# A change to a kernel

A Trainium2 kernel in Tile for eight cores. Each change is traced through the code before it is run; then its result is given, and at the end why.

## The inputs

From the reference program:

~~~python
kernel_name = 'mk_conv_seq_d2_conv_nchw512_r4_034d18'
~~~

The reference program's inputs, by name, type and shape, before any split over the cores:

~~~text
x: bfloat16 [32, 128, 32, 32]
L0_conv_W_theta: bfloat16 [64, 128]
L0_conv_b_theta: bfloat16 [64]
L0_conv_W_phi: bfloat16 [64, 128]
L0_conv_b_phi: bfloat16 [64]
L0_conv_W_fuse: bfloat16 [128, 128]
L0_conv_b_fuse: bfloat16 [128]
L1_conv_gn_w: bfloat16 [128]
L1_conv_gn_b: bfloat16 [128]
L1_conv_q_w: bfloat16 [128, 128]
L1_conv_q_b: bfloat16 [128]
L1_conv_k_w: bfloat16 [128, 128]
L1_conv_k_b: bfloat16 [128]
L1_conv_v_w: bfloat16 [128, 128]
L1_conv_v_b: bfloat16 [128]
L1_conv_p_w: bfloat16 [128, 128]
L1_conv_p_b: bfloat16 [128]
~~~

## The kernel

This version passes the check below.

~~~python
import numpy as np
import concourse.bass as bass
import concourse.tile as tile
from concourse import mybir
from concourse.libnrt import get_dma_mask_from_physical
from concourse.replica_groups import logical_to_physical_core_id
BF = mybir.dt.bfloat16
F32 = mybir.dt.float32
ALU = mybir.AluOpType
ACTF = mybir.ActivationFunctionType
ET = mybir.EngineType
N_CORES = 8
NIMG = 4
C = 128
HW = 1024
NK = HW // 128
EPS = 1e-5
GROUPS = [(0, 3), (3, 3), (6, 2)]
NHALF = 3
LAST_GROUPS = [(0, 2), (2, 2), (4, 1), (5, 1), (6, 1), (7, 1)]
ASIDE = [(0, 1, 2)] * 5 + [(0, 1), (), ()]
CHUNKS = {3: 2, 2: 4, 1: 8}
def steps_of(groups):
    return [(g, k, CHUNKS[n]) for g, (_, n) in enumerate(groups) for k in range(0, NK, CHUNKS[n])]
SUM_LO, SUM_HI = 2.0 ** -80, 2.0 ** 80
def input_shard_spec():
    return {"x": (("core_a", "core_b", "hbm"), None, None, None)}
def kernel(tc: tile.TileContext, ins: dict, outs: list) -> None:
    nc = tc.nc
    x = ins["x"]
    out = outs[0]
    xv = x.rearrange("n c h w -> n c (h w)")
    ov = out.rearrange("n c h w -> c n (h w)")
    with (
        tc.tile_pool(name="const", bufs=1) as cp,
        tc.tile_pool(name="xp", bufs=1) as xp,
        tc.tile_pool(name="work", bufs=2) as wp,
        tc.tile_pool(name="pp", bufs=4) as pp,
        tc.tile_pool(name="small", bufs=4) as sp,
        tc.tile_pool(name="turn", bufs=4) as tp,
        tc.psum_pool(name="ps_s", bufs=2) as ps_s,
        tc.psum_pool(name="ps_o", bufs=2) as ps_o,
        tc.psum_pool(name="ps_m", bufs=2) as ps_m,
    ):
        xs = [xp.tile([C, HW], BF, name=f"x{i}") for i in range(NIMG)]
        def ld(eng, name, shape, src):
            t = cp.tile(shape, BF, name=name)
            eng.dma_start(out=t[:], in_=src)
            return t
        col = lambda ap: ap.rearrange("(p o) -> p o", o=1)
        w_th = ld(nc.sync, "w_th", [64, C], ins["L0_conv_W_theta"][:, :])
        w_ph = ld(nc.sync, "w_ph", [64, C], ins["L0_conv_W_phi"][:, :])
        nc.sync.dma_start(out=xs[0][:, 0:512], in_=xv[0][:, 0:512])
        w_fu = ld(nc.sync, "w_fu", [C, C], ins["L0_conv_W_fuse"][:, :])
        nc.sync.dma_start(out=xs[0][:, 512:HW], in_=xv[0][:, 512:HW])
        warm = cp.tile([C, 512], BF, name="warm")
        nc.vector.memset(warm[:], 0.0)
        ident = cp.tile([C, C], BF, name="ident")
        nc.vector.memset(ident[:], 1.0)
        nc.gpsimd.affine_select(out=ident[:], in_=ident[:], compare_op=ALU.is_equal, fill=0.0,
                                base=0, pattern=[[-1, C]], channel_multiplier=1)
        b_th = ld(nc.gpsimd, "b_th", [64, 1], col(ins["L0_conv_b_theta"]))
        b_fu = ld(nc.gpsimd, "b_fu", [C, 1], col(ins["L0_conv_b_fuse"]))
        nc.sync.dma_start(out=xs[1][:], in_=xv[1])
        w_q = ld(nc.sync, "w_q", [C, C], ins["L1_conv_q_w"][:, :])
        w_k = ld(nc.sync, "w_k", [C, C], ins["L1_conv_k_w"][:, :])
        w_v = ld(nc.sync, "w_v", [C, C], ins["L1_conv_v_w"][:, :])
        w_p = ld(nc.gpsimd, "w_p", [C, C], ins["L1_conv_p_w"][:, :])
        gn_w = ld(nc.gpsimd, "gn_w", [C, 1], col(ins["L1_conv_gn_w"]))
        gn_b = ld(nc.gpsimd, "gn_b", [C, 1], col(ins["L1_conv_gn_b"]))
        q_b = ld(nc.gpsimd, "q_b", [C, 1], col(ins["L1_conv_q_b"]))
        v_b = ld(nc.gpsimd, "v_b", [C, 1], col(ins["L1_conv_v_b"]))
        p_b = ld(nc.gpsimd, "p_b", [C, 1], col(ins["L1_conv_p_b"]))
        for i in range(2, NIMG):
            nc.sync.dma_start(out=xs[i][:], in_=xv[i])
        gmat = cp.tile([C, C // 4, 4], F32, name="gmat")
        nc.vector.memset(gmat[:], 0.25)
        nc.gpsimd.affine_select(out=gmat[:], in_=gmat[:], compare_op=ALU.is_ge, fill=0.0,
                                base=0, pattern=[[-4, C // 4], [0, 4]], channel_multiplier=1)
        nc.gpsimd.affine_select(out=gmat[:], in_=gmat[:], compare_op=ALU.is_ge, fill=0.0,
                                base=3, pattern=[[4, C // 4], [0, 4]], channel_multiplier=-1)
        gmatb = cp.tile([C, C], BF, name="gmatb")
        vts = []
        for i in range(3):
            vt = cp.tile([C, NK, C + 1], BF, name=f"vt{i}")
            nc.vector.memset(vt[:, :, C:C + 1], 1.0)
            vts.append(vt)
        ones = cp.tile([C, 1], BF, name="ones")
        nc.vector.memset(ones[:], 1.0)
        mhalf = cp.tile([C, 1], F32, name="mhalf")
        nc.vector.memset(mhalf[:], -0.5)
        gnw_f = cp.tile([C, 1], F32, name="gnw_f")
        gnb_f = cp.tile([C, 1], F32, name="gnb_f")
        bfu_f = cp.tile([C, 1], F32, name="bfu_f")
        def mm(o, l, r, start=True, stop=True, **k):
            return nc.tensor.matmul(o, l, r, start=start, stop=stop, **k)
        def misc(shape, dt=F32):
            return ps_m.tile(shape, dt, name="misc")
        wps = ps_o.tile([C, 512], F32, name="o")
        def busy(n):
            for _ in range(n):
                mm(wps[:, 0:256], warm[:, 0:C], warm[:, 0:256])
        def combined(wl, wr, nm):
            ps = misc([C, C])
            mm(ps[:], wl[:], wr[:])
            t = cp.tile([C, C], BF, name=nm)
            nc.vector.tensor_copy(out=t[:], in_=ps[:])
            return t
        def combined_bias(w, b, nm, add=None):
            ps = misc([C, 1])
            mm(ps[:], w[:], b[:])
            t = cp.tile([C, 1], F32, name=nm)
            if add is None:
                nc.vector.tensor_copy(out=t[:], in_=ps[:])
            else:
                nc.vector.tensor_tensor(out=t[:], in0=ps[:], in1=add[:], op=ALU.add)
            return t
        def transposed(w, nm):
            ps = misc([C, C], BF)
            nc.tensor.transpose(ps[:], w[:], ident[:])
            t = cp.tile([C, C], BF, name=nm)
            nc.vector.tensor_copy(out=t[:], in_=ps[:])
            return t
        L0 = {}
        L1 = {}
        def l1_weights():
            nc.gpsimd.tensor_copy(out=gmatb[:], in_=gmat[:].rearrange("p a b -> p (a b)"))
            for d, b in ((bfu_f, b_fu), (gnw_f, gn_w), (gnb_f, gn_b)):
                nc.gpsimd.tensor_copy(out=d[:], in_=b[:])
            L1.update(at=combined(w_q, w_k, "at1"), scale=float(C) ** -0.5)
            yield
            L1.update(ab=combined_bias(w_k, q_b, "ab1"))
            wpT = transposed(w_p, "wpT")
            yield
            L1.update(wv=combined(w_v, wpT, "wv1"), bo=combined_bias(wpT, v_b, "bo1", add=p_b))
            yield
        vcnt = [0]
        recips = cp.tile([C, 2 * NIMG, NK], F32, name="recips")
        class Unit:
            def __init__(self, L, layer, i):
                self.L, self.layer, self.i = L, layer, i
                self.groups = LAST_GROUPS if layer == 1 and i == NIMG - 1 else GROUPS
                self.steps = steps_of(self.groups)
                self.vt = vts[vcnt[0] % 3]
                self.n = vcnt[0]
                self.aside = ASIDE[self.n]
                vcnt[0] += 1
                self.P, self.O, self.T = {}, {}, {}
            def begin(self, src, resid, res):
                self.src, self.resid, self.res = src, resid, res
                if self.layer == 0:
                    self.st = sp.tile([C, len(self.groups), 6], F32, name="st")
                self.y = wp.tile([C, HW], BF, name="y", bufs=2)
                self.on = wp.tile([C, NK, C], BF, name="on", bufs=2)
            def queries(self, g):
                q0, n = GROUPS[g]
                v = self.src[:, q0 * 128:(q0 + n) * 128]
                if g in self.aside:
                    return v.rearrange("p (a q i) -> p q a i", a=4, q=n)
                return v.rearrange("p (q a i) -> p q a i", a=4, q=n)
            def prep_y(self, g):
                q0, n = GROUPS[g]
                sl = slice(q0 * 128, (q0 + n) * 128)
                ps = misc([C, n * 128])
                mm(ps[:], self.L["at"][:], self.queries(g))
                nc.vector.tensor_scalar(out=self.y[:, sl], in0=ps[:],
                                        scalar1=self.L["ab"][:, 0:1], scalar2=None, op0=ALU.add)
            def prep_v(self, h):
                ps = misc([C, 4, C])
                for j in range(4):
                    k = 4 * h + j
                    mm(ps[:, j, :], self.src[:, k * 128:(k + 1) * 128], self.L["wv"][:])
                nc.vector.tensor_copy(out=self.vt[:, 4 * h:4 * h + 4, 0:C], in_=ps[:])
            def first_y(self):
                w, e = 256, GROUPS[0][1] * 128
                s0, s1 = (ps_s.tile([C, 2, 512], F32, name="s") for _ in range(2))
                v = self.queries(0)
                mm(s0[:, 0, 0:w], self.L["at"][:], v[:, 0:2])
                mm(s1[:, 0, 0:e - w], self.L["at"][:], v[:, 2:3])
                nc.scalar.activation(self.y[:, 0:w], s0[:, 0, 0:w], ACTF.Identity, bias=self.L["ab"][:, 0:1])
                nc.vector.tensor_scalar(out=self.y[:, w:e], in0=s1[:, 0, 0:e - w],
                                        scalar1=self.L["ab"][:, 0:1], scalar2=None, op0=ALU.add)
            def first_v(self, h):
                ps = misc([C, 2, C])
                for j in range(2):
                    k = 2 * h + j
                    mm(ps[:, j, :], self.src[:, k * 128:(k + 1) * 128], self.L["wv"][:])
                nc.vector.tensor_copy(out=self.vt[:, 2 * h:2 * h + 2, 0:C], in_=ps[:])
            def first_scores(self):
                w = GROUPS[0][1] * 128
                p = pp.tile([C, 2, w], BF, name="p")
                for k in range(2):
                    s = ps_s.tile([C, 2, 512], F32, name="s")[:, 0, 0:w] if k else ps_o.tile([C, w], F32, name="o")[:]
                    mm(s, self.src[:, k * 128:(k + 1) * 128], self.y[:, 0:w])
                    nc.scalar.activation(p[:, k], s, ACTF.Exp, scale=self.L["scale"])
                    self.first_v(k)
                self.P[0] = p
            def scores(self, st):
                g, k0, kn = self.steps[st]
                q0, n = self.groups[g]
                w = n * 128
                s = ps_s.tile([C, 2, 512], F32, name="s")
                for j in range(kn):
                    k = k0 + j
                    o = s[:, j // (kn // 2), (j % (kn // 2)) * w:(j % (kn // 2) + 1) * w]
                    mm(o, self.src[:, k * 128:(k + 1) * 128], self.y[:, q0 * 128:q0 * 128 + w])
                p = pp.tile([C, kn, w], BF, name="p")
                sv = s[:, :, 0:w] if kn == 2 else s[:].rearrange("p a (b w) -> p (a b) w", w=w)
                nc.scalar.activation(p[:], sv, ACTF.Exp, scale=self.L["scale"])
                self.P[st] = p
            def av(self, st, within=None):
                g, k0, kn = self.steps[st]
                q0, n = self.groups[g]
                if k0 == 0:
                    self.O[g] = ps_o.tile([C, n, C + 1], F32, name="o")
                p, o = self.P.pop(st), self.O[g]
                for j in range(kn):
                    k = k0 + j
                    for q in range(n):
                        mm(o[:, q, :], p[:, j, q * 128:(q + 1) * 128], self.vt[:, k, :],
                           start=(k == 0 and q == 0), stop=(k == NK - 1), skip_group_check=True)
                    if within and j == kn * 3 // 4 - 1:
                        within()
                if k0 + kn == NK:
                    self.norm(g)
            def last(self, st, late):
                g, k0, kn = self.steps[st]
                p = self.P.pop(st)
                s = ps_s.tile([C, 2, 512], F32, name="s")
                self.O[g] = o = s[:, 0:1, 0:C + 1]
                for k in range(kn):
                    mm(o[:, 0, :], p[:, k, :], self.vt[:, k, :], start=(k == 0), stop=(k == kn - 1))
                    if k == 1:
                        late()
                self.norm(g)
            def norm(self, g):
                q0, n = self.groups[g]
                o = self.O.pop(g)
                r = recips[:, self.n, q0:q0 + n]
                nc.vector.reciprocal(out=r, in_=o[:, :, C])
                if self.groups is LAST_GROUPS and g >= len(self.groups) - 2:
                    nc.scalar.activation(self.on[:, q0, :], o[:, 0, 0:C], ACTF.Identity, scale=r)
                    return
                nc.vector.tensor_tensor(
                    out=self.on[:, q0:q0 + n, :], in0=o[:, :, 0:C],
                    in1=r.unsqueeze(2).to_broadcast([C, n, C]), op=ALU.mult)
            def turn(self, g):
                q0, n = self.groups[g]
                w = 32 * n
                t = tp.tile([C, 4, w], BF, name="t")
                nc.vector.transpose(t[:].rearrange("p b (q i) -> p q b i", q=n),
                                    self.on[:, q0:q0 + n, :].rearrange("p q (b j) -> p q b j", b=4))
                scr = nc.dram_tensor(f"turn{self.n}_{g}", [C, 4, w], BF, kind="Internal")
                nc.sync.dma_start(out=scr[:, :, :], in_=t[:])
                self.T[g] = scr
            def back(self, g):
                scr = self.T[g]
                q0, n = self.groups[g]
                w = 32 * n
                d = tp.tile([C, 4, w], BF, name="d")
                for b in range(4):
                    nc.sync.dma_start(out=d[32 * b:32 * b + 32], in_=scr[:, b, :].rearrange("(a j) r -> j a r", a=4))
                rb = tp.tile([C, 4 * w], F32, name="rb")
                nc.gpsimd.tensor_tensor(out=rb[:], in0=self.resid[:, q0 * 128:(q0 + n) * 128],
                                        in1=self.L["bo"][:, 0:1].to_broadcast([C, 4 * w]), op=ALU.add)
                self.T[g] = d, rb
            def add(self, g):
                d, rb = self.T.pop(g)
                nc.gpsimd.tensor_tensor(out=self.res(g), in0=d[:].rearrange("p a r -> p (a r)"), in1=rb[:],
                                        op=ALU.add)
            def stats(self, g):
                nc.vector.bn_stats(out=self.st[:, g, :], in_=self.res(g))
            def post(self, g):
                q0, n = self.groups[g]
                sl = slice(q0 * 128, (q0 + n) * 128)
                t = misc([C, n * 128], BF)
                for q in range(n):
                    nc.tensor.transpose(t[:, q * 128:(q + 1) * 128], self.on[:, q0 + q, :], ident[:])
                nc.vector.scalar_tensor_tensor(
                    out=self.res(g), in0=t[:], scalar=self.L["bo"][:, 0:1], in1=self.resid[:, sl],
                    op0=ALU.add, op1=ALU.add)
                if self.layer == 0:
                    self.stats(g)
        def group_norm(x1, st, split=False):
            mv = sp.tile([C, 3], F32, name="mv")
            nc.vector.bn_aggr(out=mv[:, 0:2], in_=st[:])
            nc.vector.tensor_scalar(out=mv[:, 2:3], in0=mv[:, 0:1], scalar1=-1.0, scalar2=None, op0=ALU.mult)
            nc.vector.scalar_tensor_tensor(out=mv[:, 1:2], in0=mv[:, 0:1], scalar=mv[:, 0:1],
                                           in1=mv[:, 1:2], op0=ALU.mult, op1=ALU.add)
            if split:
                parts = sp.tile([C, 3, 3], BF, name="parts")
                nc.vector.tensor_copy(out=parts[:, 0, :], in_=mv[:])
                yield
                rest = sp.tile([C, 3], F32, name="rest")
                nc.vector.tensor_tensor(out=rest[:], in0=mv[:], in1=parts[:, 0, :], op=ALU.subtract)
                nc.vector.tensor_copy(out=parts[:, 1, :], in_=rest[:])
                yield
                nc.vector.tensor_tensor(out=parts[:, 2, :], in0=rest[:], in1=parts[:, 1, :], op=ALU.subtract)
            yield
            g = sp.tile([C, 3], F32, name="g")
            if split:
                ps = misc([C, 3, 3])
                mm(ps[:], gmatb[:], parts[:])
                yield
                nc.vector.tensor_reduce(out=g[:], in_=ps[:].rearrange("p s c -> p c s"), op=ALU.add,
                                        axis=mybir.AxisListType.X)
            else:
                ps = misc([C, 3])
                mm(ps[:], gmat[:].rearrange("p a b -> p (a b)"), mv[:])
                yield
                nc.vector.tensor_copy(out=g[:], in_=ps[:])
            var = sp.tile([C, 1], F32, name="var")
            nc.vector.scalar_tensor_tensor(out=var[:], in0=g[:, 0:1], scalar=g[:, 2:3],
                                           in1=g[:, 1:2], op0=ALU.mult, op1=ALU.add)
            rs = sp.tile([C, 1], F32, name="rs")
            nc.vector.tensor_scalar(out=var[:], in0=var[:], scalar1=0.0, scalar2=EPS, op0=ALU.max, op1=ALU.add)
            nc.gpsimd.tensor_tensor(out=rs[:], in0=var[:], in1=mhalf[:], op=ALU.pow)
            yield
            a = sp.tile([C, 1], F32, name="a")
            nc.vector.tensor_tensor(out=a[:], in0=rs[:], in1=gnw_f[:], op=ALU.mult)
            nb = sp.tile([C, 1], F32, name="nb")
            nc.vector.scalar_tensor_tensor(out=nb[:], in0=g[:, 0:1], scalar=a[:, 0:1],
                                           in1=gnb_f[:], op0=ALU.mult, op1=ALU.subtract)
            h = wp.tile([C, HW], BF, name="h")
            nc.vector.tensor_scalar(out=h[:], in0=x1[:], scalar1=a[:, 0:1], scalar2=nb[:, 0:1],
                                    op0=ALU.mult, op1=ALU.subtract)
            yield h
        x1s = [xp.tile([C, HW], BF, name=f"x1_{i}") for i in range(NIMG)]
        PIECES = [(i, q0 * 128, n * 128) for i in range(NIMG - 1) for q0, n in GROUPS]
        PIECES += [(NIMG - 1, q0 * 128, 256) for q0 in range(0, NK, 2)]
        HALVED = range(len(PIECES) - NHALF, len(PIECES))
        gather = [xp.tile([C, N_CORES, w], BF, name=f"ga{j}") for j, (_, _, w) in enumerate(PIECES)]
        flag = cp.tile([1, 1], F32, name="flag")
        flags = cp.tile([1, N_CORES, 1], F32, name="flags")
        def check_sums():
            f = sp.tile([C, 2 * NIMG * NK], F32, name="f")
            ok = sp.tile([C, 2 * NIMG * NK], BF, name="ok")
            rv = recips[:].rearrange("p u q -> p (u q)")
            nc.vector.tensor_scalar(out=f[:], in0=rv, scalar1=1.0 / SUM_HI, scalar2=None, op0=ALU.is_ge)
            nc.vector.scalar_tensor_tensor(out=ok[:], in0=rv, scalar=1.0 / SUM_LO, in1=f[:],
                                           op0=ALU.is_le, op1=ALU.mult)
            return ok
        def count(ok):
            ps = misc([1, 2 * NIMG * NK])
            mm(ps[:], ones[:], ok[:])
            nc.vector.tensor_reduce(out=flag[:], in_=ps[:], op=ALU.min, axis=mybir.AxisListType.X)
        with tc.manual_schedule(engines={ET.PE, ET.DVE, ET.Activation, ET.Pool, ET.SP}), \
             tc.collective(replica_groups=[list(range(N_CORES))],
                           shared_outs=[g[:] for g in gather] + [flags[:]], sems=len(PIECES) + NHALF + 2) as cc:
            FAR = {p: len(PIECES) + j for j, p in enumerate(HALVED)}
            LOCAL, FLAG = len(PIECES) + NHALF, len(PIECES) + NHALF + 1
            LATE = len(PIECES) - 2
            def part(t):
                return lambda g: t[:, GROUPS[g][0] * 128:(GROUPS[g][0] + GROUPS[g][1]) * 128]
            def own(u):
                def at(g):
                    q0, n = u.groups[g]
                    for piece, (pi, c0, w) in enumerate(PIECES):
                        if pi == u.i and c0 <= q0 * 128 < c0 + w:
                            return gather[piece][:, 0, q0 * 128 - c0:(q0 + n) * 128 - c0]
                return at
            def send(piece):
                now = len(GROUPS) <= piece < LATE
                for arm in tc.SwitchCoreId([ET.Pool, ET.SP] if now else [ET.Pool]):
                    rank, base, dst, masks = routes(arm)
                    if rank == 0:
                        cc.wait_entry_barrier(synchronizes=[gather[piece][:, 1:8, :]])
                        if now:
                            store(piece, masks)
                    else:
                        far = rank >= 4 and piece in FAR
                        cc.remote_dma(gather[piece][:, rank, :], gather[piece][:, 0, :],
                                      remote_sem=cc.sems[FAR[piece] if far else piece],
                                      pid=dst % 8, routing_id=arm.pa.rid,
                                      dma_engine_mask=masks[rank], local_sem=cc.sems[LOCAL])
            def routes(arm):
                rank = arm.logical % 8
                base = arm.logical - rank
                node = arm.pa.node_id
                dst = logical_to_physical_core_id(base, node)
                masks = {r: get_dma_mask_from_physical(logical_to_physical_core_id(base + r, node), dst)
                         for r in range(1, 8)}
                return rank, base, dst, masks
            def store(piece, masks):
                i, c0, w = PIECES[piece]
                halves = [(piece, 0, 4), (FAR[piece], 4, 8)] if piece in FAR else [(piece, 0, 8)]
                for sem, r0, r1 in halves:
                    first = max(r0, 1)
                    total = sum(masks[r].bit_count() for r in range(first, r1))
                    cc.wait_inc(cc.sems[sem], total, acquire=[gather[piece][:, first:r1, :]])
                    nc.sync.dma_start(out=ov.rearrange("c (r i) f -> c r i f", r=8)[:, r0:r1, i, c0:c0 + w],
                                      in_=gather[piece][:, r0:r1, :])
            def stores(piece):
                for arm in tc.SwitchCoreId([ET.Pool, ET.SP]):
                    rank, base, dst, masks = routes(arm)
                    if rank == 0:
                        store(piece, masks)
            def finish():
                for arm in tc.SwitchCoreId([ET.Pool, ET.SP]):
                    rank, base, dst, masks = routes(arm)
                    if rank == 0:
                        for piece in range(LATE, len(PIECES)):
                            store(piece, masks)
                    else:
                        cc.wait_inc(cc.sems[LOCAL], len(PIECES) * masks[rank].bit_count(),
                                    acquire_for_writing=[g[:, 0, :] for g in gather], block_collective=True)
            def deliver(u, g):
                q0, n = u.groups[g]
                for piece, (pi, c0, w) in enumerate(PIECES):
                    if pi == u.i and c0 <= q0 * 128 < c0 + w:
                        if (q0 + n) * 128 == c0 + w:
                            send(piece)
                            return piece
            order = [(0, 0), (0, 1), (0, 2), (1, 0), (0, 3), (1, 1), (1, 2), (1, 3)]
            l0 = {}
            def begin(u, h=None):
                if u.layer == 0:
                    u.begin(xs[u.i], xs[u.i], part(x1s[u.i]))
                    l0[u.i] = u
                else:
                    u.begin(h, x1s[u.i], own(u))
            gns, normed = {}, {}
            def norm(u, k, split=False):
                if k == 0:
                    gns[u.i] = group_norm(x1s[u.i], l0[u.i].st, split)
                h = next(gns[u.i])
                if k == 5:
                    normed[u.i] = h
            def plan(n):
                at, after = ({st: [] for st in range(len(units[n].steps))} for _ in range(2))
                inside = {}
                u = units[n]
                if n == 0:
                    w = l1_weights()
                    for st in (2, 3, 4):
                        at[st].append(lambda: next(w))
                else:
                    at[0].append(lambda: u.prep_v(1))
                    at[2 if n > 0 else 3].append(lambda: u.prep_y(2))
                if n + 1 < len(units):
                    nx = units[n + 1]
                    if nx.layer == 0:
                        at[5].append(lambda: begin(nx))
                    else:
                        if nx.i not in gns:
                            at[0].append(lambda: norm(nx, 0))
                            inside[2] = lambda: norm(nx, 3)
                            after[2].append(lambda: norm(nx, 4))
                        at[4].append(lambda: norm(nx, 5))
                        at[5].append(lambda: begin(nx, normed[nx.i]))
                    early = n + 2 < len(units) and n >= 3 and units[n + 2]
                    if early and early.layer == 1 and early.i < NIMG - 1:
                        at[3].append(lambda: norm(early, 0, True))
                        at[4].append(lambda: norm(early, 1))
                        at[5].append(lambda: norm(early, 2))
                        inside[7] = lambda: norm(early, 3)
                        after[7].append(lambda: norm(early, 4))
                    at[6].append(lambda: nx.prep_y(0))
                    at[7].append(lambda: nx.prep_v(0))
                    at[8].append(lambda: nx.prep_y(1))
                return at, after, inside
            def delivered(u, g, n, st):
                piece = deliver(u, g)
                if piece is not None and piece < len(GROUPS):
                    turned.append((due(4, (7, 9, 15)[piece]), lambda n2, st2: stores(piece)))
                    turned.sort(key=lambda e: e[0])
            units = [Unit(L0 if layer == 0 else L1, layer, i) for layer, i in order]
            u0 = units[0]
            busy(11)
            wact = sp.tile([C, 1], F32, name="wact")
            nc.scalar.activation(wact[:], warm[:, 0:1], ACTF.Exp)
            L0.update(at=combined(w_th, w_ph, "at0"), bo=bfu_f, scale=0.125)
            busy(1)
            L0.update(ab=combined_bias(w_ph, b_th, "ab0"))
            u0.begin(xs[0], xs[0], part(x1s[0]))
            l0[0] = u0
            u0.first_y()
            L0["wv"] = transposed(w_fu, "wv0")
            busy(2)
            u0.first_scores()
            u0.scores(1)
            u0.prep_y(1)
            u0.av(0)
            u0.scores(2)
            u0.prep_v(1)
            u0.av(1)
            u0.scores(3)
            u0.prep_y(2)
            pend = []
            turned = []
            def due(n, st):
                while n + 1 < len(units) and st >= len(units[n].steps):
                    st -= len(units[n].steps)
                    n += 1
                return n * 16 + min(st, len(units[n].steps) - 1)
            for n, u in enumerate(units):
                nxt = units[n + 1] if n + 1 < len(units) else None
                at, after, inside = plan(n)
                NS = len(u.steps)
                for st in range(2 if n == 0 else 0, NS):
                    if st + 2 < NS:
                        u.scores(st + 2)
                    elif nxt is not None:
                        nxt.scores(st + 2 - NS)
                    for f in at[st]:
                        f()
                    def post():
                        if pend and pend[0][2] <= (n, st):
                            pu, pg, _ = pend.pop(0)
                            pu.post(pg)
                            if pu.layer == 1:
                                delivered(pu, pg, n, st)
                    while turned and turned[0][0] <= n * 16 + st:
                        _, f = turned.pop(0)
                        f(n, st)
                    if nxt is None and st == NS - 1:
                        u.last(st, post)
                        for g in (len(u.groups) - 2, len(u.groups) - 1):
                            u.post(g)
                        deliver(u, g)
                        break
                    if nxt is not None or st < 2:
                        post()
                    for f in after[st]:
                        f()
                    g, k0, kn = u.steps[st]
                    ending = nxt is None and st >= 2 and pend
                    block = ending and u.groups[pend[0][1]][1] == 1
                    u.av(st, within=post if ending and not block else inside.get(st))
                    if block and st + 3 <= NS:
                        post()
                    if k0 + kn == NK and g in u.aside:
                        def added(n2, st2, u=u, g=g):
                            u.add(g)
                            if u.layer == 1:
                                delivered(u, g, n2, st2)
                        lag = 9 if u.layer else 8
                        turned.append((due(n, st + 1), lambda n2, st2, u=u, g=g: u.turn(g)))
                        turned.append((due(n, st + 4), lambda n2, st2, u=u, g=g: u.back(g)))
                        turned.append((due(n, st + lag), added))
                        if u.layer == 0:
                            turned.append((due(n, st + lag + 1), lambda n2, st2, u=u, g=g: u.stats(g)))
                        turned.sort(key=lambda e: e[0])
                    elif k0 + kn == NK:
                        lag = 1 if nxt is None and st + 3 < NS else 2
                        pend.append((u, g, (n, st + lag) if st + lag < NS else (n + 1, st + lag - NS)))
            count(check_sums())
            inc = cc.remote_dma_broadcast_einops(flags[:], flag[:], remote_sem=cc.sems[FLAG],
                                                 repeat="R p c -> S p R c")
            finish()
            cc.wait_inc(cc.sems[FLAG], inc, acquire=[flags[:]])
        low = sp.tile([1, 1], F32, name="low")
        bad = sp.tile([1, 1], mybir.dt.int32, name="bad")
        nc.vector.tensor_reduce(out=low[:], in_=flags[:].rearrange("p r c -> p (r c)"), op=ALU.min,
                                axis=mybir.AxisListType.X)
        nc.vector.tensor_scalar(out=bad[:], in0=low[:], scalar1=float(C) - 0.5, scalar2=None, op0=ALU.is_lt)
        cond = nc.values_load(bad[:], min_val=0, max_val=1)
        def safe_layer(L, src, resid, dst):
            y = wp.tile([C, HW], BF, name="y", bufs=2)
            vt = vts[0]
            for h in range(2):
                sl = slice(h * 512, (h + 1) * 512)
                ps = misc([C, 512])
                mm(ps[:], L["at"][:], src[:, sl])
                nc.vector.tensor_scalar(out=y[:, sl], in0=ps[:], scalar1=L["ab"][:, 0:1], scalar2=None,
                                        op0=ALU.add)
                ps = misc([C, 4, C])
                for j in range(4):
                    k = 4 * h + j
                    mm(ps[:, j, :], src[:, k * 128:(k + 1) * 128], L["wv"][:])
                nc.vector.tensor_copy(out=vt[:, 4 * h:4 * h + 4, 0:C], in_=ps[:])
            with tc.For_i(0, HW, 128) as q:
                sl = bass.ds(q, 128)
                yq = sp.tile([C, C], BF, name="yq")
                nc.vector.tensor_copy(out=yq[:], in_=y[:, sl])
                s = ps_s.tile([C, 2, 512], F32, name="s")
                for h in range(2):
                    mm(s[:, h, :], yq[:], src[:, h * 512:(h + 1) * 512])
                m = sp.tile([C, 1], F32, name="m")
                nc.vector.tensor_reduce(out=m[:], in_=s[:], op=ALU.max, axis=mybir.AxisListType.XY)
                nc.vector.tensor_scalar(out=m[:], in0=m[:], scalar1=-L["scale"], scalar2=None, op0=ALU.mult)
                p = pp.tile([C, HW], BF, name="p")
                nc.scalar.activation(p[:], s[:].rearrange("p a b -> p (a b)"), ACTF.Exp,
                                     bias=m[:, 0:1], scale=L["scale"])
                t = misc([C, HW], BF)
                for k in range(NK):
                    nc.tensor.transpose(t[:, k * 128:(k + 1) * 128], p[:, k * 128:(k + 1) * 128], ident[:])
                pt = pp.tile([C, HW], BF, name="p")
                nc.vector.tensor_copy(out=pt[:], in_=t[:])
                o = ps_o.tile([C, C + 1], F32, name="o")
                for k in range(NK):
                    mm(o[:], pt[:, k * 128:(k + 1) * 128], vt[:, k, :], start=(k == 0), stop=(k == NK - 1))
                r = sp.tile([C, 1], F32, name="r")
                nc.vector.reciprocal(out=r[:], in_=o[:, C:C + 1])
                on = sp.tile([C, C], BF, name="on1")
                nc.vector.tensor_scalar(out=on[:], in0=o[:, 0:C], scalar1=r[:, 0:1], scalar2=None, op0=ALU.mult)
                t = misc([C, C], BF)
                nc.tensor.transpose(t[:], on[:], ident[:])
                nc.vector.scalar_tensor_tensor(out=dst[:, sl], in0=t[:], scalar=L["bo"][:, 0:1],
                                               in1=resid[:, sl], op0=ALU.add, op1=ALU.add)
        with tc.If(cond != 0, preferred_fallthrough_block=False):
            res = pp.tile([C, NIMG, HW], BF, name="sres", bufs=1)
            xt = pp.tile([C, HW], BF, name="sx", bufs=1)
            x1t = pp.tile([C, HW], BF, name="sx1", bufs=1)
            x2t = pp.tile([C, HW], BF, name="sx2", bufs=1)
            with tc.For_i(0, NIMG, 1) as i:
                nc.sync.dma_start(out=xt[:], in_=x[bass.ds(i, 1)].rearrange("n c h w -> (n c) (h w)"))
                safe_layer(L0, xt, xt, x1t)
                st = sp.tile([C, 2, 6], F32, name="st2")
                for h in range(2):
                    nc.vector.bn_stats(out=st[:, h, :], in_=x1t[:, h * 512:(h + 1) * 512])
                safe_layer(L1, list(group_norm(x1t, st))[-1], x1t, x2t)
                nc.vector.tensor_copy(out=res[:, bass.ds(i, 1), :], in_=x2t[:].unsqueeze(1))
            ga = wp.tile([C, N_CORES, NIMG * HW], BF, name="safe", bufs=1)
            with tc.collective(replica_groups=[list(range(N_CORES))], shared_outs=[ga[:]], sems=1) as cc:
                inc = cc.remote_dma_broadcast_einops(ga[:], res[:].rearrange("p i f -> p (i f)"),
                                                     remote_sem=cc.sems[0], repeat="R p f -> S p R f")
                cc.wait_inc(cc.sems[0], inc, acquire=[ga[:]])
                nc.sync.dma_start(out=ov, in_=ga[:].rearrange("p r (i f) -> p (r i) f", i=NIMG))
~~~

## The check

Each version is built for the chip and then run in the instruction-level simulator with its race detector on. The run must end, and the outputs must be finite and agree with the reference within bounds. A version can fail by a data race, a semaphore race, a deadlock, NaN or inf, wrong values, a read of memory that it has not written, or a refusal by the build. The simulator fills memory that was never written with NaN and refuses most reads of bytes that still belong to an earlier tile. Tile gives a tile its slot at its first write; tiles of one tag take their slots in the order in which the code first writes them, while other ready work may be reordered; a deadlock over slots is found when the kernel is built.

## Change 1, to the kernel above

~~~diff
--- before.py
+++ after.py
@@ -450,14 +450,11 @@
                         at[5].append(lambda: begin(nx, normed[nx.i]))
                     early = n + 2 < len(units) and n >= 3 and units[n + 2]
                     if early and early.layer == 1 and early.i < NIMG - 1:
-                        at[3].append(lambda: norm(early, 0, True))
-                        at[4].append(lambda: norm(early, 1))
-                        at[5].append(lambda: norm(early, 2))
-                        inside[7] = lambda: norm(early, 3)
-                        after[7].append(lambda: norm(early, 4))
-                    at[6].append(lambda: nx.prep_y(0))
-                    at[7].append(lambda: nx.prep_v(0))
-                    at[8].append(lambda: nx.prep_y(1))
+                        at[2].append(lambda: norm(early, 0, True))
+                        at[3].append(lambda: norm(early, 1))
+                        at[4].append(lambda: norm(early, 2))
+                        inside[6] = lambda: norm(early, 3)
+                        after[6].append(lambda: norm(early, 4))
                 return at, after, inside
             def delivered(u, g, n, st):
                 piece = deliver(u, g)
~~~

### Trace

1. The single hunk lies inside `plan(n)`.
 - The five calls of `norm(early, k)` each move one step up: `at[3]`, `at[4]`, `at[5]`, `inside[7]`, `after[7]` become `at[2]`, `at[3]`, `at[4]`, `inside[6]`, `after[6]`. They touch the `sp` tags `mv`, `parts`, `rest`, `g`, `var`, `rs` and one `misc` PSUM tile.
 - Three lines go without replacement: `at[6]` with `nx.prep_y(0)`, `at[7]` with `nx.prep_v(0)`, `at[8]` with `nx.prep_y(1)`. They touch tag `y` (`wp`, two slots), the constant tiles `vt0` to `vt2`, and three `misc` tiles per unit.

2. Step counts come first. `GROUPS = [(0, 3), (3, 3), (6, 2)]` with `CHUNKS` 3 to 2 and 2 to 4 gives 4 + 4 + 2 = 10 steps for a usual unit. Unit 7, with `LAST_GROUPS`, has 2 + 2 + 1 + 1 + 1 + 1 = 8. Indices 2 to 6 therefore exist in the `at` and `after` dictionaries of every unit that uses them.

3. Does the earlier `early` start read statistics not yet traced? The condition `n >= 3`, layer 1 and `early.i < NIMG - 1` admits n = 3 (`units[5]`, image 1) and n = 4 (`units[6]`, image 2). For n = 5 the candidate is `units[7]`, image 3, which is excluded. Image 1 is unit 1, whose groups are all aside. Its last group ends at step 9, and its statistics are queued for `due(n, st + lag + 1)` = due(1, 18), that is unit 2, step 8. Image 2 is unit 2, so its last statistics land at unit 3, step 8. The reads now sit at unit 3, step 2 and unit 4, step 2, after both. The `st` tile is complete in code order.

4. Does the generator still advance in order? With `split` it yields after `parts[:, 0]`, after `parts[:, 1]`, after `parts[:, 2]`, after the matmul, after `rs`, and then yields `h`. The calls now fall at steps 2, 3, 4, inside the `av` of 6, and after 6... In the code `for f in after[st]` runs before `u.av(st, within=...)`, so `after[6]` would run ahead of `inside[6]`.

5. Step 4 needs closer reading, because that order would hold in the passing code for step 7 as well. The function `norm(u, k)` uses k only for two tests, `k == 0` and `k == 5`. Every other call is just `next(gns[u.i])`. The `after` call at step 6 thus performs the matmul resume and the `inside` call performs the `rs` resume. The labels 3 and 4 are swapped, but the generator resumes in its own sequence. The `h` resume comes in the next unit through `norm(nx, 5)` at step 4. The total of six resumes is unchanged, so the move itself closes.

6. Could the moved `inside[6]` overwrite another entry? `inside[2]` is set only when `nx.i not in gns` and `nx` is layer 1, so at n = 2 and n = 6; `early` entries exist only at n = 3 and 4. No key is written twice. At step 6 the chunk is `kn = 2`, so `kn * 3 // 4 - 1` = 0 and `within` fires at j = 0. It does get called.

7. Now the removed `prep_y(0)`. Who else writes `y[:, 0:384]` of a unit after unit 0? The writers of `self.y` are `prep_y` and `first_y`. `u0.first_y()` is called for unit 0 only. The surviving `prep_y` calls are `u0.prep_y(1)`, `u0.prep_y(2)` and, for n greater than 0, `at[2 if n > 0 else 3].append(lambda: u.prep_y(2))`. That last one writes `slice(768, 1024)` alone. For unit 1, columns 0 to 767 have no writer at all.

8. Who reads them? At n = 0, st = 8, `st + 2 < NS` is 10 < 10, false, so `nxt.scores(st + 2 - NS)` calls `units[1].scores(0)`. It issues `mm(o, self.src[...], self.y[:, q0 * 128:q0 * 128 + w])` with q0 = 0, w = 384. Unit 1's `y` was made by `begin(nx)` at `at[5]` as a fresh `wp.tile([C, HW], BF, name="y", bufs=2)`. At this point no instruction has written any byte of it; its first write would be `prep_y(2)` in unit 1, step 2.

9. Might the old `y` contents of unit 0 serve? The tag has two slots, and unit 0 holds one. The first write of a tile assigns its slot, so a read before any write has no bytes of its own to meet. If a second slot were supplied, it would be memory never written, which the simulator holds as NaN. Neither reading gives a defined operand.

10. The middle trips repeat this. Unit 4 (image 3, layer 0) gets `begin` at n = 3 step 5 and scores at n = 3 steps 8 and 9, again with no writer for columns 0 to 767. In unit 1 itself, `scores(4)` reads columns 384 to 767 at step 2, also unwritten. For the last trip, unit 7's groups at columns 0 to 767 have no writer either.

11. The removed `prep_v(0)` has the same effect on values. `vts[1]` receives only `nc.vector.memset(vt[:, :, C:C + 1], 1.0)` and `prep_v(1)` for k = 4 to 7. `units[1].av(0)` multiplies by `self.vt[:, 0, :]`, whose first 128 columns are unwritten. `vts[0]` would hold unit 0's values when unit 3 takes it, giving stale data. These all come after the score read of step 8.

12. Does the removal of three `misc` users cause a slot cycle? The ring of two `misc` slots loses complete pairs of matmul and evacuation, so no reader is left waiting on a missing tile. No semaphore increments are written by hand in the removed lines.

13. Weighing: the moved group-norm calls are sound. The removed preparation is certain on every schedule: unit 1's first score matmul reads `y[:, 0:384]` before anything writes it. NaN in the outputs, or wrong values, would be a later consequence of the same read. A refusal while building over a tile with no slot remains a possible form, but the nature is an unwritten read. The forecast is a failure by reading memory that was never written.

Verdict before the run: it reads memory that it has not written, or goes out of bounds (chance of passing: 2 in 100).

### Result

The version read memory that it had not written, or went out of bounds.

~~~text
concourse.bass_interp.WorkerFailure: Worker process crashed during simulation: 1 (exit code 1), 2 (exit code 1), 3 (exit code 1), 4 (exit code 1), 5 (exit code 1), 6 (exit code 1), 7 (exit code 1), 8 (exit code 1)
Worker 1 raised RuntimeError: Attempt to read data for sbuf tensor y_368 (id: 78) accessed memory that's uninitialized
(The other workers' errors are in this exception's `raised`, and on stderr.)
~~~

## Trying a fix

Steps 7, 8 and 11 found this fault. All eight workers refuse a read of uninitialized `y_368`, likely unit 1's `y` read by `scores(0)`. A repair must supply `y[:, 0:768]` and the first half of `vt`, after `begin(nx)` at step 5 and before their readers.

~~~diff
--- before.py
+++ after.py
@@ -456,4 +456,7 @@
                         inside[6] = lambda: norm(early, 3)
                         after[6].append(lambda: norm(early, 4))
+                    at[6].append(lambda: nx.prep_y(0))
+                    at[7].append(lambda: nx.prep_v(0))
+                    at[8].append(lambda: nx.prep_y(1))
                 return at, after, inside
             def delivered(u, g, n, st):
~~~

The three calls return for every next unit, so each score matmul and each `av` finds its operands written. The group-norm calls stay one step earlier; their statistics are complete by step 8 of the preceding unit. The new order puts the norm's `misc` tile between `prep_y(0)` and `prep_v(0)`, but every such tile is evacuated before two more follow, so no slot cycle is expected. Chance of passing: 94 in 100.

The patched version passed the check.

The pass confirms that the three restored calls close the unwritten read, and it bears out the forecast that no slot cycle follows. It does not separate them: no run restored one call alone. The patched version was not run on a chip. It cures the fault with no added ordering, keeps the five moved `norm(early, k)` calls and gives up only the deletions.

## Why change 1 failed

The rule that decides the case is that every byte of an ordinary matmul's operands (not a transpose's) must be written before it is read; it comes from the check. Before the change `prep_y(0)` at step 6, `prep_v(0)` at step 7 and `prep_y(1)` at step 8 protected the next unit's readers, the first of them traced at step 8.

By the code a chip would be harmed too: in every unit after unit 0 the scores of query columns 0 to 767 would be computed from leftover SBUF bytes, and `av` would read leftover bytes as the values of chunks 0 to 3.

The trace in hindsight. Steps 7 and 8 decided it, and both hold. A recount agrees on the 10 and 8 steps, on `slice(768, 1024)`, on the statistics due at unit 2 step 8 and unit 3 step 8, and on six resumes of the split generator; step 5 rightly settled step 4's worry about call order.

The result settles step 13's doubt over a build refusal: the kernel built, and the simulator stopped on the read. Of step 9's two alternatives the message fits memory never written. The patched version keeps the moved calls and passes, which bears out steps 3 to 6 in the simulator. Step 11's missing `prep_v(0)` never showed in a message of its own, since the read of `y` stopped the run, and that line is back in the patched version.

To carry over. When a hunk that reschedules calls also drops some lines, list for each dropped call the bytes it alone wrote and find the first read of them. Here the next unit's scores, issued two steps ahead, met the gap first.
